# A change to a kernel

A Trainium2 kernel in Tile. Each change is traced through the code before it is run; then its result is given, and at the end why.

## The reference

~~~python
import numpy as np
import jax
import jax.numpy as jnp
def _softmax(x, axis=-1):
    return jax.nn.softmax(x, axis=axis)
def _gelu(x):
    return jax.nn.gelu(x, approximate=True)
def _silu(x):
    return jax.nn.silu(x)
def _sigmoid(x):
    return jax.nn.sigmoid(x)
def _layernorm(x, axis=-1, eps=1e-05):
    m = jnp.mean(x, axis=axis, keepdims=True)
    v = jnp.var(x, axis=axis, keepdims=True)
    return (x - m) / jnp.sqrt(v + eps)
def _scatter_add(tgt, idx, src, axis=0):
    return tgt.at[idx].add(src)
def _segment_sum(src, seg, n):
    return jax.ops.segment_sum(src, seg, n)
kernel_name = 'mk_adaln_d1_jaxref_r4_0a29e5'
def setup_inputs(seed: int=0):
    np.random.seed(seed)
    _w = jnp.asarray
    def _L0_attn_setup():
        import jax, jax.numpy as jnp
        import numpy as np
        B, C, L = (64, 128, 1024)
        key = jax.random.key(seed)
        x = jax.random.normal(key, (B, C, L), dtype=jnp.float32)
        return {'x': x}
    _L0_attn_in = _L0_attn_setup()
    def _L0_ffn_setup():
        import jax, jax.numpy as jnp
        import numpy as np
        D_MODEL = 1024
        D_FF = 2752
        key = jax.random.key(seed)
        k1, k2, k3, k4 = jax.random.split(key, 4)
        x = jax.random.normal(k1, (2, 512, D_MODEL), dtype=jnp.float32)
        W_gate = jax.random.normal(k2, (D_FF, D_MODEL), dtype=jnp.float32) * D_MODEL ** (-0.5)
        W_up = jax.random.normal(k3, (D_FF, D_MODEL), dtype=jnp.float32) * D_MODEL ** (-0.5)
        W_down = jax.random.normal(k4, (D_MODEL, D_FF), dtype=jnp.float32) * D_FF ** (-0.5)
        return {'x': x, 'W_gate': W_gate, 'W_up': W_up, 'W_down': W_down}
    _L0_ffn_in = _L0_ffn_setup()
    _L0_c = _w((lambda *s: np.random.randn(*s).astype(np.float32) * 0.05)(2, 1024))
    _L0_wmod = _w((lambda *s: np.random.randn(*s).astype(np.float32) * 0.05)(1024, 6 * 1024) * 1024 ** (-0.5))
    _d = {'L0_attn_x': _L0_attn_in['x'], 'L0_ffn_W_gate': _L0_ffn_in['W_gate'], 'L0_ffn_W_up': _L0_ffn_in['W_up'], 'L0_ffn_W_down': _L0_ffn_in['W_down'], 'L0_c': _L0_c, 'L0_wmod': _L0_wmod}
    _x0 = _d['L0_attn_x']
    _d['L0_attn_x'] = jax.random.normal(jax.random.fold_in(jax.random.key(seed), 1), (2, 2048, 1024), dtype=_x0.dtype)
    del _x0
    return _d
def reference(L0_attn_x, L0_ffn_W_gate, L0_ffn_W_up, L0_ffn_W_down, L0_c, L0_wmod):
    def _L0_attn_ref(x):
        import jax, jax.numpy as jnp
        import numpy as np
        B, C, L = (64, 128, 1024)
        b, c, l = x.shape
        q = jnp.transpose(x, (2, 0, 1))
        scale = jnp.asarray(c, x.dtype) ** 0.5
        scores = jnp.einsum('lnc,lmc->lnm', q, q) / scale
        prob = jax.nn.softmax(scores, axis=-1)
        msg = jnp.einsum('lnm,lmc->lnc', prob, q)
        return x + jnp.transpose(msg, (1, 2, 0))
    def _L0_ffn_ref(x, W_gate, W_up, W_down):
        import jax, jax.numpy as jnp
        import numpy as np
        D_MODEL = 1024
        D_FF = 2752
        out_shape = x.shape[:-1] + (W_down.shape[0],)
        xf = x.reshape(-1, x.shape[-1])
        up = jnp.einsum('td,fd->tf', xf, W_up)
        gate = jax.nn.silu(jnp.einsum('td,fd->tf', xf, W_gate))
        h = gate * up
        y = jnp.einsum('tf,df->td', h, W_down)
        return y.reshape(out_shape)
    x = L0_attn_x
    mod = (_silu(L0_c) @ L0_wmod).reshape(L0_c.shape[0], 6, 1, -1)
    sa, ca, ga, sb, cb, gb = (mod[:, 0], mod[:, 1], mod[:, 2], mod[:, 3], mod[:, 4], mod[:, 5])
    ga = (2 * (ga >= 0) - 1) * jnp.maximum(jnp.abs(ga), 0.25)
    gb = (2 * (gb >= 0) - 1) * jnp.maximum(jnp.abs(gb), 0.25)
    h = _layernorm(x, axis=-1) * (1 + ca) + sa
    x = x + ga * _L0_attn_ref(h)
    h = _layernorm(x, axis=-1) * (1 + cb) + sb
    x = x + gb * _L0_ffn_ref(h, L0_ffn_W_gate, L0_ffn_W_up, L0_ffn_W_down)
    return x
_drawn_inputs = setup_inputs
def setup_inputs(seed=0):
    import zlib
    import numpy as np
    out = dict(_drawn_inputs(seed))
    spreads = {}
    factors = {}
    for name, (base, spread) in spreads.items():
        noise = np.random.default_rng([zlib.crc32(name.encode()), seed]).standard_normal(out[name].shape)
        drawn = base * np.exp(spread * noise) if base else spread * noise
        out[name] = jnp.asarray(drawn.astype(out[name].dtype))
    for name, factor in factors.items():
        out[name] = (out[name] * factor).astype(out[name].dtype)
    return out
~~~

## The kernel

This version passes the check below. Parts that the changes do not touch are left out, as marked.

~~~python
from contextlib import ExitStack, contextmanager
import concourse.bass as bass
import concourse.tile as tile
from concourse import bass_isa, mybir
from concourse._compat import with_exitstack
F32 = mybir.dt.float32
F16 = mybir.dt.float16
I32 = mybir.dt.int32
AF = mybir.ActivationFunctionType
ALU = mybir.AluOpType
AX = mybir.AxisListType
PSUM = bass.MemoryType.PSUM
DRAM = bass.MemoryType.DRAM
P = 128
D = 1024
KB = D // P
# ... lines 17 to 23 left out
KH = KD // 2
TU = 256
# ... lines 26 to 41 left out
    (14, 5, False, (('+', 0, 0),)),
    (8, 2, False, (('-', 3, 3), ('-', 5, 5), ('s', 3),)),
    (0, 0, False, (('+', 1, 1),)),
    (16, 4, False, ()),
    (11, 5, True, (('+', 0, 0), ('-', 5, 5),)),
    (20, 4, False, (('-', 4, 4), ('h', 4, 3, 1, 0),)),
    (1, 2, False, (('-', 2, 2),)),
    (24, 1, False, (('+', 5, 5),)),
    (4, 5, True, (('c', 3),)),
    (23, 3, False, (('c', 4),)),
    (13, 2, False, (('-', 3, 3),)),
    (18, 5, False, (('+', 2, 2), ('s', 2),)),
    (21, 1, True, (('-', 3, 3), ('+', 4, 4), ('s', 3),)),
    (5, 3, False, ()),
    (15, 2, False, (('-', 0, 0), ('+', 4, 4), ('s', 0),)),
    (19, 3, False, (('-', 1, 1), ('h', 1, 0, 1, 1),)),
    (22, 0, False, (('+', 5, 5), ('r', 4, 4), ('h', 5, 2, 0, 0), ('h', 4, 3, 0, 1),)),
)
G_LEFT = (
    ('e', 13, 1, 1), ('e', 12, 4, 1), ('e', 17, 10, 1), ('o', 't', 12, '-', 0), ('e', 15, 't', 1),
    ('o', 0, 0, '+', 1), ('o', 12, 12, '-', 0), ('o', 't', 0, '-', 10), ('e', 2, 't', 1), ('o', 't', 12, '+', 9),
    ('e', 11, 't', 1), ('o', 't', 2, '-', 0), ('e', 21, 't', -1), ('o', 16, 10, '+', 11), ('e', 10, 16, -1),
    ('o', 16, 9, '-', 16), ('o', 10, 10, '+', 12), ('o', 't', 10, '-', 8), ('e', 14, 't', -1), ('o', 8, 0, '-', 8),
    ('o', 't', 8, '-', 9), ('e', 9, 't', -1), ('o', 9, 9, '-', 13), ('e', 24, 9, -1), ('o', 9, 9, '+', 15),
    ('o', 't', 9, '-', 11), ('e', 6, 't', -1), ('o', 0, 4, '+', 0), ('e', 3, 0, 1), ('o', 't', 0, '-', 16),
    ('e', 8, 't', -1), ('o', 't', 5, '+', 0), ('e', 16, 't', -1), ('o', 15, 15, '+', 16), ('o', 16, 1, '-', 16),
    ('e', 1, 16, 1), ('o', 13, 13, '-', 15), ('o', 15, 15, '+', 12), ('o', 't', 3, '+', 13), ('e', 18, 't', 1),
    ('o', 't', 13, '-', 7), ('e', 20, 't', -1), ('o', 't', 13, '-', 2), ('e', 7, 't', 1), ('o', 3, 3, '+', 2),
    ('o', 't', 3, '-', 16), ('e', 4, 't', 1), ('o', 7, 6, '+', 7), ('e', 25, 7, 1), ('o', 2, 2, '-', 14),
    ('e', 23, 2, -1), ('o', 6, 6, '+', 2), ('o', 't', 6, '-', 4), ('e', 5, 't', -1), ('o', 14, 14, '-', 7),
    ('o', 't', 15, '+', 14), ('e', 22, 't', 1), ('o', 14, 13, '-', 14), ('e', 0, 14, -1), ('o', 't', 5, '-', 14),
    ('e', 19, 't', -1),
)
G_RIGHT = (
    ('e', 9, 0), ('e', 24, 1), ('e', 16, 2), ('e', 19, 3), ('e', 23, 4), ('e', 25, 5), ('e', 26, 6), ('e', 4, 7),
    ('o', 't', 7, '-', 4), ('e', 7, 't'), ('o', 't', 4, '-', 5), ('e', 21, 't'), ('o', 5, 5, '-', 7), ('e', 5, 5),
    ('o', 5, 1, '+', 5), ('e', 12, 5), ('o', 't', 1, '-', 0), ('e', 14, 't'), ('o', 't', 6, '-', 7), ('e', 18, 't'),
    ('o', 8, 0, '-', 2), ('e', 8, 8), ('o', 't', 8, '-', 5), ('e', 3, 't'), ('o', 5, 0, '-', 5), ('e', 2, 5),
    ('o', 't', 8, '-', 6), ('e', 10, 't'), ('o', 2, 2, '+', 6), ('o', 6, 4, '-', 6), ('e', 6, 6),
    ('o', 't', 6, '+', 5), ('e', 17, 't'), ('o', 't', 8, '-', 7), ('e', 1, 't'), ('o', 7, 3, '+', 7), ('e', 20, 7),
    ('o', 't', 4, '-', 7), ('e', 0, 't'), ('o', 't', 2, '-', 7), ('e', 22, 't'), ('o', 't', 7, '-', 0),
    ('e', 11, 't'), ('o', 't', 7, '-', 1), ('e', 15, 't'), ('o', 1, 1, '-', 8), ('o', 't', 1, '-', 3),
    ('e', 13, 't'),
)
# ... lines 86 to 92 stand in the diff
    nc = tc.nc
    V, S, G, T, Q = nc.vector, nc.scalar, nc.gpsimd, nc.tensor, nc.sync
    const = ctx.enter_context(tc.tile_pool(name="const", bufs=1))
    small = ctx.enter_context(tc.tile_pool(name="small", bufs=2))
    tmp = ctx.enter_context(tc.tile_pool(name="tmp", bufs=2))
    evp = ctx.enter_context(tc.tile_pool(name="evp", bufs=2))
    wp = ctx.enter_context(tc.tile_pool(name="wp", bufs=5))
    dr = ctx.enter_context(tc.tile_pool(name="dr", bufs=1, space=DRAM))
    ps = ctx.enter_context(tc.tile_pool(name="ps", bufs=2, space=PSUM))
    def ct(shape, name, dt=F32):
        return const.tile(shape, dt, tag=name, name=name)
    big = ct([P, 3, KB * 2 * TU], "big")
    hbt = ct([P, 8 * 4 * TU], "hbt")
    H = ct([P, NF + 1, 2, TU], "H")
    rot = ct([P, 2 * KH * TU], "rot")
    mix = ct([P, 4 * D + 3 * 2 * TU], "mix")
    wt = mix[:, 0:2 * D].bitcast(F16).rearrange("p (a b c d) -> p a b c d", a=2, b=2, c=KB)
    hp = mix[:, 2 * D:3 * D].bitcast(F16).rearrange("p (a b c) -> p a b c", a=2, b=2)
    bct = ct([P, 2, 2, TU], "bct")
    rot16 = rot.bitcast(F16).rearrange("p (s h k c) -> p s h k c", s=2, h=2, k=KH)
    zt = big[:, 2].rearrange("p (k n c) -> p k n c", k=KB, n=2)
    made = [x[1] for x in G_RIGHT if x[0] == "e"]
    hb16 = hbt.bitcast(F16).rearrange("p (o h k c) -> p o h k c", o=16, h=2, k=2)
    rb16 = rot.bitcast(F16).rearrange("p (o h k c) -> p o h k c", o=10, h=2, k=2)
    hk16 = H[:, KD].rearrange("p n c -> p (n c)").bitcast(F16).rearrange("p (h k c) -> p h k c", h=2, k=2)
    homes = [hb16[:, i] for i in range(16)] + [rb16[:, i] for i in (5, 6, 7, 8, 9, 0, 1, 2, 3, 4)] + [hk16]
    def right_of(o):
        return homes[made.index(o)]
    def plain_of(k, n):
        return right_of(G_PLAIN[2 * k + n])
    def place(i):
        return mix[:, 3 * D + i * 2 * TU:3 * D + (i + 1) * 2 * TU]
    flat = lambda t: t.rearrange("p a b -> p (a b)")
    def xtile(u):
        return big[:, u % 2].rearrange("p (k n c) -> p k n c", k=KB, n=2)
    ident = ct([P, P], "ident")
    index = tmp.tile([P, P], F32, tag="acc", name="index", bufs=1)
    V.memset(index[:, 0:1], 0.0)
    one = ct([P, 1], "one")
    V.memset(one, 1.0)
    for n in (1, 2, 4, 8, 16, 32, 64):
        V.tensor_single_scalar(index[:, n:2 * n], index[:, 0:n], float(n), ALU.add)
    at_p = ps.tile([P, 1], F32, tag="st", name="at_p")
    T.matmul(at_p, index[0:1, :], one[0:1], start=True, stop=True)
# ... lines 137 to 139 left out
    V.memset(ones, 1.0 / D)
    pick = ct([P, 34], "pick")
    V.memset(pick, 0.0)
    V.memset(pick[:, 2:3], 1.0 / D)
# ... lines 144 to 160 left out
    def top(col):
        a = small.tile([P, 1], F32, tag="p2g", name="p2g", bufs=3)
# ... lines 163 to 171 left out
    def sumsq(src, col):
        n = src.shape[-1] * (src.shape[-2] if src.ndim > 2 else 1)
        j = evp.tile([P, D], BF16, tag="junk", name="junk", bufs=1) if n <= D else mix[:, 4 * D:].bitcast(BF16)
# ... lines 175 to 179 left out
    def rsqrt(dst, v, shape, pool, tag):
# ... lines 181 to 183 left out
        for o in range(0, n, P):
            V.reciprocal(dst[:, o:min(n, o + P)], s[:, o:min(n, o + P)])
        V.scalar_tensor_tensor(s, v, EPS, dst, ALU.add, ALU.mult)
        V.scalar_tensor_tensor(s, s, -0.5, dst, ALU.mult, ALU.mult)
        V.scalar_tensor_tensor(dst, s, 1.5, dst, ALU.add, ALU.mult)
# ... lines 189 to 198 left out
    craw = small.tile([P, KB, 2], F32, tag="craw", name="craw", bufs=1)
# ... lines 200 to 210 left out
    slots_x = [hbt[:, i * 2 * D:(i + 1) * 2 * D].rearrange("p (k c) -> p k c", k=2) for i in range(4)]
    slots.insert(3, mix[:, 0:2 * D].rearrange("p (k c) -> p k c", k=2))
    last_load = [None]
    def mod_load(j, kk, slots):
        wm = slots[kk % len(slots)]
        last_load[0] = Q.dma_start(wm, wmod[2 * kk * P:(2 * kk + 2) * P, j * D:(j + 1) * D].rearrange("(k p) e -> p k e", p=P))
# ... lines 217 to 224 left out
    def mod_row(j, pm, E=S):
        row = evp.tile([P, 512], F32, tag="ev", name=f"row{j}", bufs=3)
# ... lines 227 to 245 left out
    def mod_section(j, slots, tag):
        pm = ps.tile([P, 512], F32, tag=tag, name=f"pm{j}")
        for kk in range(KB // 2):
            mod_mul(pm, kk, mod_load(j, kk, slots))
            yield
# ... lines 251 to 257 left out
    hpf = mix[:, 2 * D:3 * D]
    xnat = [t.rearrange("p (c e) -> p c e", c=2) for r in (hbt, big[:, 1], rot)
            for t in (r[:, i * 2 * D:(i + 1) * 2 * D] for i in range(r.shape[-1] // (2 * D)))]
# ... lines 261 to 303 left out
    def z_of(E, s, n, c):
        src, dst = x_tiles(s)[n][:, c], z_tiles(s)[n][:, c]
        r, nb = toks[:, s, 0, n, c:c + 1], nbs[:, s % 2, n, c:c + 1]
        if E is S:
            S.activation(dst, src, AF.Identity, scale=r, bias=nb)
        else:
            E.tensor_scalar(dst, src, r, nb, ALU.mult, ALU.add)
# ... lines 311 to 323 left out
    def x_turned(dst, k, pz, E):
        d = dst[:, k].rearrange("p n (c t) -> p n c t", c=NC)
# ... lines 326 to 332 left out
    def square(s, n, c):
        zq = wp.tile([P, 2 * KH * P], F16, tag="w", name="zq").bitcast(F32)[:, 0:D]
# ... lines 335 to 395 left out
    dgu = {(p, i): dr.tile([P, 2 * min(2, NF - 2 * p) * 4 * P], F16, tag=f"dgu{p}_{i}", name=f"dgu{p}_{i}")
# ... lines 397 to 399 left out
    dq = {(q, j): dr.tile([P, 2 * NL], F16, tag=f"dq{q}_{j}", name=f"dq{q}_{j}") for q in range(NQ) for j in range(13)}
# ... lines 401 to 403 left out
    dwd = {(m, i): dr.tile([P, 2 * KH * P], F16, tag=f"dwd{m}_{i}", name=f"dwd{m}_{i}")
# ... lines 405 to 424 left out
    class Pair:
        def __init__(self, p, slots, base=None):
# ... lines 427 to 429 left out
            self.sq = small.tile([P, 4 if base is None else 2], F32, tag="sqp", name="sqp", bufs=3)
            self.w = {}
        def load(self, blocks=(0, 2, 3, 1)):
            for i in blocks:
                mark["load"] = Q.dma_start(self.q[i], gu_src(self.p)[:, i])
        def sums(self, i):
            sumsq(self.q[i], self.sq[:, i:i + 1])
        def sums_of_two(self, i):
            sumsq(self.base[:, 2 * i * self.n:2 * (i + 1) * self.n], self.sq[:, i:i + 1])
        def scale_start(self):
            c = small.tile([P, 1], F32, tag="sqc", name="sqc")
            V.tensor_reduce(c, self.sq, AX.X, ALU.max)
            return bound(c)
        def scale_end(self, pa):
            pow2_end(pa, self.s, inv_gu[:, self.p:self.p + 1])
        def scale(self):
            self.scale_end(laid_out(self.scale_start()))
        def scale_of_top(self, a):
            pow2_of(a, self.s, inv_gu[:, self.p:self.p + 1])
        def inv(self):
            V.tensor_scalar(inv_f[:, self.p:self.p + 1], inv_gu[:, self.p:self.p + 1], mods["inv_h"], None, ALU.mult)
        def block(self, i):
            w = self.w[i] = wtile(2 * self.n, "wq")
            split(w[:, 0:self.n], w[:, self.n:], self.q[i], self.s, on_pool=i % 2 == 1 and self.p == 1)
            self.store(i, w)
        def high(self, i, on_pool):
            w = self.w[i] = wtile(2 * self.n, "wq")
            high(w[:, 0:self.n], self.q[i], self.s, on_pool)
        def low(self, i):
            w = self.w[i]
            V.scalar_tensor_tensor(w[:, self.n:], self.q[i], self.s, w[:, 0:self.n], ALU.mult, ALU.subtract)
        def store(self, i, w):
            Q.dma_start(dgu[self.p, i], w)
    class Feed:
        def __init__(self, u):
            pairs_of = lambda p: [(dgu[p, i], 2 * min(2, NF - 2 * p) * 4 * P) for i in range(4)]
            self.items = [(dq[q, j], 2 * NL) for q in GROUPS[u] for j in range(13)]
            self.items += [x for p in as_is(u) for x in pairs_of(p)] + [(dgl, 2 * D)]
            self.w = []
            self.ahead()
        def ahead(self):
            while self.items and len(self.w) < AHEAD:
                src, n = self.items.pop(0)
                w = wtile(n, "wg")
                Q.dma_start(w, src)
                self.w.append(w)
        def take(self):
# ... lines 477 to 483 stand in the diff
    AHEAD = 4
    READY = 3
    def scales_of_groups():
        V.tensor_tensor(s_q[:, 0], s_gu[:, 0:NP:2], s_gu[:, 1:NP:2], ALU.min)
# ... lines 488 to 494 stand in the diff
        regs.append(more.pop(0))
        use = lambda x: [r for r in (x[1:3] + x[4:5] if x[0] == "o" else x[2:3]) if r != "t"]
        ends = {}
        for at, x in enumerate(G_LEFT):
            for r in use(x):
                if r < 16:
                    ends[r // 2] = at
        def load(q, i):
            pair, up = G_ROWS[i // 2]
            Q.dma_start(regions[i], gu_src(2 * q + pair)[:, 2 * up + i % 2])
        at_of = {r: i for i, (r, *_) in enumerate(G_STEPS)}
        starts = {}
# ... lines 507 to 524 stand in the diff
                    if to == "t":
                        last = dst
                else:
                    _, r, src, sign = x
                    ns += 1
                    w = place(ns % 5).bitcast(F16).rearrange("p (h f c) -> p h f c", h=2, f=2)
                    s = s_q[:, int(sign < 0), q:q + 1]
                    split(w[:, 0], w[:, 1], reg(src), s)
                    j = at_of[r]
                    Q.dma_start(dq[q, j // 2][:, j % 2 * NL:(j % 2 + 1) * NL], w.rearrange("p h f c -> p (h f c)"))
                for i, e in ends.items():
                    if e == at and nxt is not None:
                        load(nxt, i)
                if x[0] == "e":
                    yield
    spare = hbt[:, KB * 2 * TU:]
    def four(base, n=D):
        return [base[:, i * n:(i + 1) * n] for i in range(4)]
    Hf = H.rearrange("p a n c -> p (a n c)")
    HT = 2 * TU
    PLACE = {2: spare, 3: mix[:, 0:4 * D], 4: Hf[:, 12 * HT:20 * HT], 5: mix[:, 0:4 * D], 6: Hf[:, 12 * HT:20 * HT],
             7: mix[:, 0:4 * D], 8: Hf[:, 14 * HT:22 * HT], 9: mix[:, 0:4 * D], 10: Hf[:, 18 * HT:22 * HT]}
    class Down:
        def __init__(self):
            n = self.n = KH * P
            self.q = [rot[:, i * n:(i + 1) * n] for i in range(4)]
            self.place = [spare[:, i * n:(i + 1) * n].bitcast(F16).rearrange("p (g h c) -> p g h c", g=2, h=2)
                          for i in range(3)]
            self.at, self.w = 0, {}
        def load(self, m, blocks):
            for i in blocks:
                Q.dma_start(self.q[i], wd[m][:, i])
        def sums(self, i):
            if i == 0:
                self.sq = small.tile([P, 2], F32, tag="sqd", name="sqd")
            sumsq(rot[:, 2 * i * self.n:2 * (i + 1) * self.n], self.sq[:, i:i + 1])
        def scale_start(self):
            c = small.tile([P, 1], F32, tag="sqc", name="sqc")
            V.tensor_reduce(c, self.sq, AX.X, ALU.max)
            return bound(c)
        def scale_of_top(self, m, a):
            pow2_of(a, s_wd, inv_wd[:, m:m + 1])
        def src(self, i):
            return self.q[{3: 1, 5: 0, 6: 3, 7: 2, **PLAIN}[i]].rearrange("p (g c) -> p g c", g=2)
        def highs(self, ids):
            for i in ids:
                self.w[i] = self.place[self.at % 3]
                self.at += 1
                high(self.w[i][:, :, 0], self.src(i), s_wd, False)
        def lows(self, m, ids):
            for i in ids:
                w = self.w.pop(i)
                V.scalar_tensor_tensor(w[:, :, 1], self.src(i), s_wd, w[:, :, 0], ALU.mult, ALU.subtract)
                Q.dma_start(dwd[m, i], w.rearrange("p g h c -> p (g h c)"))
    def prep_wd_last():
        r, r1 = [spare[:, i * D:(i + 1) * D] for i in range(2)]
# ... lines 581 to 583 left out
        yield
# ... lines 585 to 587 left out
        s = small.tile([P, 1], F32, tag="s_wl", name="s_wl", bufs=1)
        scale_of(sq, s, inv_wd[:, 4:5])
        V.tensor_scalar(gbt, mods[5], inv_wd[:, 4:5], None, ALU.mult)
        yield
# ... lines 592 to 595 left out
        yield
    class LeftOver:
        r = hpf
        def load(self):
            Q.dma_start(self.r, wgl)
# ... lines 601 to 605 left out
        def high(self, a):
# ... lines 607 to 609 left out
            w = self.w = wtile(2 * D, "wl0")
            high(w[:, 0:D], self.r, s, False)
        def low(self):
            V.scalar_tensor_tensor(self.w[:, D:], self.r, self.s, self.w[:, 0:D], ALU.mult, ALU.subtract)
            Q.dma_start(dgl, self.w)
    def mod_b_shift():
        mx = small.tile([P, 1], F32, tag="mx1", name="mx1", bufs=1)
# ... lines 617 to 637 left out
    def prep(u):
        xt, z = xtile(u), zt
        def load(q):
            Q.dma_start(xt[:, q:q + 2].rearrange("p k n c -> p (k n c)"), xT[u][:, q * 2 * TU:(q + 2) * 2 * TU])
        load(0)
# ... lines 643 to 647 left out
        for q in range(0, KB, 2):
            if q + 2 < KB:
                load(q + 2)
            for k in range(q, q + 2):
                V.tensor_tensor(zf[:, k], xf[:, k], nb[1], ALU.add)
                V.tensor_tensor(zf[:, k], zf[:, k], nb[0], ALU.mult)
                yield
        new_acc = lambda: tmp.tile([P, 2 * TU], F32, tag="acc", name="acc", bufs=1)
        def total(acc, name):
            t = tmp.tile([P, 2 * TU], F32, tag="o", name=name, bufs=3)
            G.partition_all_reduce(t, acc, P, bass_isa.ReduceOp.add)
            S.activation(t, t, AF.Copy, scale=1.0 / D)
            return t
        acc = new_acc()
        for q in range(KB):
            o = tmp.tile([P, 2, TU], F32, tag="o", name="o", bufs=3)
# ... lines 664 to 666 left out
            yield
# ... lines 668 to 670 left out
            yield
        mean = total(acc, "mean")
        yield
        acc = new_acc()
        for q in range(KB):
# ... lines 676 to 678 left out
            else:
                sq = tmp.tile([P, 2 * TU], F32, tag="o", name="sq", bufs=3)
                S.activation(sq, zf[:, q], AF.Square)
                E.tensor_tensor(acc, acc, sq, ALU.add)
            yield
        pv = total(acc, "var")
        yield
        r2 = tmp.tile([P, 2 * TU], F32, tag="r2", name="r2")
        rsqrt(r2, pv, [P, 2 * TU], tmp, "r2")
        yield
        r2 = r2.rearrange("p (n c) -> p n c", n=2)
        for n in range(2):
            for q in range(KB):
# ... lines 692 to 694 left out
                if q % 2:
                    yield
    class Second:
# ... lines 698 to 703 left out
        def load(self, q):
            Q.dma_start(self.x[:, q:q + 2].rearrange("p k n c -> p (k n c)"), xT[1][:, q * 2 * TU:(q + 2) * 2 * TU])
# ... lines 706 to 710 left out
        def y_start(self, qs):
            for q in qs:
                o = self.o[q] = tmp.tile([P, 2, TU], F32, tag="o", name="o", bufs=3)
                for n in range(2):
                    S.activation(o[:, n], zt[:, q, 0], AF.Identity, scale=alpha[:, n, 0, q:q + 1], bias=beta[:, n, q:q + 1])
        def y_end(self, qs):
            for q in qs:
                o = self.o.pop(q)
# ... lines 719 to 721 left out
                if q == 0:
                    self.acc = tmp.tile([P, 2 * TU], F32, tag="acc", name="acc", bufs=1)
                else:
                    V.tensor_tensor(self.acc, self.xf[:, 0] if q == 1 else self.acc, self.xf[:, q], ALU.add)
        def total(self, name):
            t = self.t = tmp.tile([P, 2 * TU], F32, tag="r2", name=name)
            G.partition_all_reduce(t, self.acc, P, bass_isa.ReduceOp.add)
        def mean(self):
            S.activation(self.t, self.t, AF.Copy, scale=1.0 / D)
# ... lines 731 to 733 left out
        def squares(self, qs):
            for q in qs:
                if q == 0:
                    sq = self.acc = tmp.tile([P, 2 * TU], F32, tag="acc", name="acc", bufs=1)
                else:
                    sq = self.o[q] = tmp.tile([P, 2 * TU], F32, tag="o", name="sq", bufs=3)
                S.activation(sq, self.zf[:, q], AF.Square)
        def add(self, qs):
            for q in qs:
                V.tensor_tensor(self.acc, self.acc, self.o.pop(q), ALU.add)
        def root(self):
            self.s = tmp.tile([P, 2 * TU], F32, tag="o", name="rs", bufs=3)
# ... lines 746 to 756 left out
        def rest(self):
            self.total("var")
            yield
            self.mean()
            self.root()
            self.r = tmp.tile([P, 2 * TU], F32, tag="r2", name="r2")
            yield
            for i in range(7):
                self.rsqrt(i)
                if i in (1, 3, 6):
                    yield
            for n in range(2):
                for q in range(KB):
# ... lines 770 to 772 left out
                    if q % 2:
                        yield
    def first_y(between):
# ... lines 776 to 778 left out
        out_tile = lambda: tmp.tile([P, 2, TU], F32, tag="o", name="o", bufs=3)
# ... lines 780 to 799 left out
        mean = evp.tile([P, 512], F32, tag="ev", name="mean", bufs=3)[:, 0:P]
# ... lines 801 to 809 left out
    def first_dev(pm, between):
        nb = 2 * TU // P
        pv = ps.tile([P, P], F32, tag="st", name="pvar")
        for q in range(KB):
            V.tensor_tensor(zf0[:, q], xf0[:, q], pm, ALU.subtract)
            sq = (evp.tile([P, 2, TU], F32, tag="ev", name="sqe", bufs=3).rearrange("p n c -> p (n c)") if q % 2 else
                  tmp.tile([P, 2 * TU], F32, tag="o", name="sq", bufs=3))
# ... lines 817 to 839 left out
    def right_gu(u):
        regs = [zt[:, 2 * k:2 * k + 2, n] for k in range(4) for n in range(2)]
        if u > 1:
            regs.append(tmp.tile([P, 2 * TU], F32, tag="acc", name="reg", bufs=1).rearrange("p (k c) -> p k c", k=2))
        last = None
        for x in G_RIGHT:
# ... lines 846 to 848 left out
            if x[0] == "o":
                _, to, a, sign, b = x
                dst = (tmp.tile([P, 2 * TU], F32, tag="o", name="sum", bufs=3).rearrange("p (k c) -> p k c", k=2)
                       if to == "t" else regs[to])
                V.tensor_tensor(dst, reg(a), reg(b), ALU.add if sign == "+" else ALU.subtract)
                if to == "t":
                    last = dst
            else:
# ... lines 857 to 859 left out
                yield
    hb0 = hbt[:, 0:KB * 2 * TU].bitcast(F16).rearrange("p (h k c) -> p h k c", h=2, k=KB)
    late = []
    def gu_plain(p, tick, asq):
# ... lines 864 to 867 left out
        for at, i in enumerate((0, 2, 1, 3) if p == 0 else range(4)):
            m, kh = i // 2, i % 2
            w = pairs[p].w.pop(i).rearrange("p (h f k c) -> p h f k c", h=2, f=nf, k=4)
            fkj = [(f, k, j) for f in range(nf) for k in range(4) for j in range(3)]
            if p == 0 and i < 3:
                fkj.sort(key=lambda t: (0, 1 if i == 2 else 3, 2)[t[2]])
# ... lines 874 to 877 left out
            if kh and m == 0:
                for f in range(nf):
                    pt["s", f] = evp.tile([P, 2, TU], F32, tag="ev", name="silp", bufs=3)
# ... lines 881 to 885 left out
            tick(at)
    def gu_as_is(p, take, asq, tick):
# ... lines 888 to 891 left out
        for i in range(4):
# ... lines 893 to 901 left out
            if kh:
                for f in range(nf):
                    if m == 0:
                        sil = evp.tile([P, 2, TU], F32, tag="ev", name="silp", bufs=3)
# ... lines 906 to 911 left out
    def run_gen(g):
        return next(g, 0) != 0
    gbw = ct([P, KB, 2], "gbw")
    gbt = ct([P, KB, 2], "gbt")
    def gu_group(q, take, asq, tick):
# ... lines 917 to 919 left out
        e.append(evp.tile([P, 2, TU], F32, tag="ev", name="e", bufs=3))
        for at, (r, a, first, reads) in enumerate(G_STEPS):
            if at % 2 == 0:
                w2 = take().rearrange("p (t h f k c) -> p t h f k c", t=2, h=2, f=2, k=2)
            w, right = w2[:, at % 2], right_of(G_OPERAND[r])
# ... lines 925 to 929 left out
            for x in reads:
# ... lines 931 to 934 left out
                elif x[0] == "h":
                    _, u, s, pair, n = x
                    p = 2 * q + pair
                    mark["vec"] = V.scalar_tensor_tensor(H[:, 2 * p:2 * p + 2, n], e[u], inv, e[s], ALU.mult, ALU.mult)
                else:
                    sign, src, dst = x
                    in0, in1 = (acc[a], e[src]) if sign == "r" else (e[src], acc[a])
                    mark["vec"] = V.tensor_tensor(e[dst], in0, in1, ALU.add if sign == "+" else ALU.subtract)
            tick(at)
        for p in (2 * q, 2 * q + 1):
            sumsq(H[:, 2 * p:2 * p + 2].rearrange("p f n c -> p (f n c)"), asq[:, p:p + 1])
    def gu_left_over(u, w, asq, between=lambda: None):
# ... lines 947 to 953 left out
                             stop=k == KB - 1 and j == 2, skip_group_check=True)
        between()
        inv = inv_f[:, NP + 1:NP + 2]
        sl = place(0).rearrange("p (n c) -> p n c", n=2)
        up = evp.tile([P, 2, TU], F32, tag="ev", name="up", bufs=3)
        S.activation(sl[0:FT], pl[0:FT], AF.Silu, scale=inv[0:FT])
        S.activation(up[0:FT], pl[FT:P], AF.Copy, scale=inv[FT:P])
        V.memset(asq[:, NP + 1:NP + 2], 0.0)
        V.tensor_tensor(H[0:FT, NF], up[0:FT], sl[0:FT], ALU.mult)
        sumsq(H[0:FT, NF].rearrange("p n c -> p (n c)"), asq[0:FT, NP + 1:NP + 2])
    def unit(u, side, nxt):
        xt = xtile(u)
        asq = small.tile([P, NP + 2], F32, tag="asq", name="asq")
        sc = [small.tile([P, 1], F32, tag=f"sA{i}", name=f"sA{i}") for i in range(2)]
        iv = [small.tile([P, 1], F32, tag=f"iA{i}", name=f"iA{i}") for i in range(2)]
        def close_scale(i, lo, hi):
            c = small.tile([P, 1], F32, tag="cm", name="cm")
            V.tensor_reduce(c, asq[:, lo:hi], AX.X, ALU.max)
            pow2_from_sumsq(c, sc[i], iv[i])
        hq = {(i, n): H[:, KH * i:KH * (i + 1), n] for i in range(2) for n in range(2)}
        b11, b12, b21, b22 = hq[0, 0], hq[0, 1], hq[1, 0], hq[1, 1]
        CH = ((0, 4), (4, 7), (7, 10))
        def right_dn(si):
            i = DN_STEPS[si][1]
            dst = rot16[:, si % 2]
            for lo, hi in CH:
                c = lambda t: t[:, lo:hi]
                if i == 5:
                    V.tensor_tensor(c(b11), c(b12), c(b11), ALU.subtract)
                if i == 6:
                    V.tensor_tensor(c(b11), c(b22), c(b11), ALU.subtract)
                if i == 7:
                    V.tensor_tensor(c(b12), c(b22), c(b12), ALU.subtract)
                if i == 4:
                    V.tensor_tensor(c(b21), c(b21), c(b11), ALU.subtract)
                src = c({1: b11, 5: b11, 6: b11, 2: b21, 7: b12, 3: b22, 4: b21}[i])
                mark["lo", si] = split(dst[:, 0, lo:hi], dst[:, 1, lo:hi], src, sc[0])
                mark["hi", si] = mark["hi"]
        wd_last = prep_wd_last()
        taken = 0
        def tick(at=None, more=True):
            nonlocal taken
            taken += 1
            if "vec" not in mark:
# ... lines 998 to 1004 stand in the diff
        at_build = None
        if u == 0:
            for p in range(NP + 1):
                def tick(i):
                    if p == 0:
                        first_tick(i)
                    else:
                        later_tick(p, i, asq, sc[0], iv[0], lambda: right_dn(0))
                gu_plain(p, tick, asq)
        else:
            feed = feeds.pop(u)
# ... lines 1016 to 1022 stand in the diff
                for _ in at_build[0]:
                    pass
                at_build = None
            close_scale(0, 0, NP)
            gu_as_is(NP, feed.take, asq, lambda: tick(more=u == 1))
        if u == 0:
            gu_left_over(u, left.w, asq, between=beside_left_over)
            in_text.close()
            in_order.close()
            side = second.rest()
        else:
            right_dn(0)
            gu_left_over(u, feed.take(), asq)
        close_scale(1, NP, NP + 2)
        @contextmanager
        def behind(si):
            with tc.issue_after(mark["lo", si].ins), tc.issue_after(mark["hi", si].ins):
                yield
        if u == 0:
            with behind(0):
                for m in range(KB):
                    V.tensor_scalar(gbw[:, m], mods[5][:, m], inv_wd[:, m % 4:m % 4 + 1], None, ALU.mult)
                next(wd_last)
        cA = small.tile([P, KB, 2], F32, tag="cA", name="cA")
        cB = small.tile([P, KB, 2], F32, tag="cB", name="cB")
        V.tensor_scalar(cA, gbw, iv[0], None, ALU.mult)
        if u:
            V.tensor_scalar(cB, gbt, iv[1], None, ALU.mult)
        acc = {(a, h): ps.tile([P, 2, TU], F32, tag=a, name=f"d{a}{h}") for a in "XYZ" for h in range(2)}
        def add_to(a, h, j, m, n):
            V.scalar_tensor_tensor(xt[:, m, n], acc[a, h][:, j], cA[:, m, n:n + 1], xt[:, m, n], ALU.mult, ALU.add)
        TO = {0: ("12", "21", "22"), 1: ("22",), 2: ("12",), 3: ("11",), 4: ("22",), 5: ("12",), 6: ("21",)}
        seen = set()
        for si, (a, i) in enumerate(DN_STEPS):
            if si + 1 < 7:
                right_dn(si + 1)
            else:
                for f in range(2):
                    n = FT if f else P
                    split(hp[0:n, f, 0], hp[0:n, f, 1], H[0:n, KD + f].rearrange("p n c -> p (n c)"), sc[1][0:n])
                S.copy(hp[FT:P, 1, 0], hp[0:FT, 1, 1])
            for mm in range(4):
                h, j = mm // 2, mm % 2
                w = wtile(2 * KH * P, f"wd{i}_{mm}")
                Q.dma_start(w, dwd[mm, i])
                w = w.rearrange("p (g h k c) -> p g h k c", g=2, h=2, k=KH // 2)
                for k in range(KH):
                    for jj, (wa, ha) in enumerate(PARTS):
                        T.matmul(acc[a, h][:, j], w[:, k // 5, wa, k % 5], rot16[:, si % 2, ha, k], start=(a, h) not in seen,
                                 stop=k == KH - 1 and jj == 2, skip_group_check=True)
                        seen.add((a, h))
            for h in range(2):
                for to in TO[si]:
                    for j in range(2):
                        add_to(a, h, j, 2 * h + j + 4 * (to[0] == "2"), int(to[1] == "2"))
            if u == 0 and si < 2:
                with behind(si + 1):
                    next(wd_last)
                    if si == 0:
# ... lines 1082 to 1087 stand in the diff
                        for _ in range(5):
                            run_gen(side)
                if si == READY:
                    for _ in side:
                        pass
                if si >= READY:
# ... lines 1094 to 1099 stand in the diff
            pB = ps.tile([P, 2 * TU], F32, tag="XZ"[m % 2], name="pB")
            for i, (k, wa, ha) in enumerate(LAST):
                T.matmul(pB, wt[:, k, wa, m, :], hp[:, k, ha, :], start=i == 0, stop=i == len(LAST) - 1)
            for n in range(2):
                V.scalar_tensor_tensor(xt[:, m, n], pB[:, n * TU:(n + 1) * TU], cB[:, m, n:n + 1], xt[:, m, n],
                                       ALU.mult, ALU.add)
            if nxt is not None:
                run_gen(nxt)
            if nxt is None and m > 3:
                Q.dma_start(out[u][:, m:m + 1], xt[:, m:m + 1].rearrange("p m n c -> p m (n c)"))
            elif m % 2:
                Q.dma_start(out[u][:, m - 1:m + 1], xt[:, m - 1:m + 1].rearrange("p m n c -> p m (n c)"))
    def first_tick(i):
        if i == 0:
            for k, b in enumerate((0, 2, 1, 3)):
                pairs[0].store(b, first_w[b])
                second.load(2 * k)
        if i == 1:
            w5.append(mod_load(5, 3, slots[5:6]))
        if i == 2:
            pairs[1].scale_end(laid_out(bounds[1]))
            pairs[1].inv()
            for b in range(2):
                pairs[1].block(b)
            late.pop(0)()
        if i == 3:
            for b in range(2, 4):
                pairs[1].block(b)
            for b in range(2):
                pairs[2].sums_of_two(b)
            top(epst)
        if i > 1:
            steps_of(5, w5, (i - 2,))
    T_WD = {9 * m + 4: m for m in range(4)}
    LOADS = {}
    SUMS = {4 * q - 7 + b: ((q, b),) for q in range(3, NP) for b in range(2)} | {34: ((NP, 0), (NP, 1))}
    for q in (4, 5, 6, 7, 9):
        LOADS.update({4 * (q - 3) + b + 1: (q, (b,)) for b in range(4)})
    LOADS.update({21: (8, (3,)), 22: (8, (0,)), 23: (8, (1,)), 24: (8, (2,)),
                  31: (10, (0, 1)), 32: (10, (2, 3))})
    Z = {4: (0, 1), 5: (2, 3), 6: (4, 5), 7: (6, 7)}
    Y0 = {7: (0,), 8: (1,), 9: (2,), 14: (3,), 15: (4,), 16: (5,), 17: (6,), 18: (7,)}
    Y1 = {8: (0,), 9: (1,), 14: (2,), 15: (3,), 16: (4,), 17: (5,), 18: (6,), 23: (7,)}
    SUB = {26: (0, 1), 27: (2,), 32: (3, 4), 33: (5,), 34: (6,), 35: (7,)}
    SQ = {27: (0, 1), 28: (2,), 33: (3, 4), 34: (5,), 35: (6,), 36: (7,)}
    ADD = {28: (1,), 32: (2,), 34: (3, 4), 35: (5,), 36: (6,), 37: (7,)}
    def load_of(q, bs):
        if q not in pairs:
            pairs[q] = Pair(q, None, PLACE[q])
        pairs[q].load(bs)
    def later_tick(p, i, asq, s_h, inv_h, right):
# ... lines 1151 to 1155 left out
        if t == 4:
            down.load(0, range(4))
        elif t in T_WD:
            down.load(T_WD[t], (0,))
# ... lines 1160 to 1170 left out
        if asqs and (i == 3 or t == 40):
            asqs.pop()()
# ... lines 1173 to 1175 left out
        if 4 < t <= 4 * NP:
# ... lines 1177 to 1180 left out
            if t == 35:
                left.load()
# ... lines 1183 to 1202 left out
        second.squares(SQ.get(t, ()))
        if t == 38:
            left.sums()
        if t == 39:
            tops["left"] = top(left.scale_start())
        if t == 40:
            left.high(tops.pop("left"))
        if t == 41:
            left.low()
        if t == 6:
            row_of(5)
        if t == 8:
            mod_put(5, pts[5])
            gate(mods[5])
        if t == 41:
            c = small.tile([P, 1], F32, tag="cm", name="cm")
            V.tensor_reduce(c, asq[:, 0:NP], AX.X, ALU.max)
            tops["h"] = top(bound(c))
        if t == 42:
            pow2_of(tops.pop("h"), s_h, inv_h)
        if t == 43:
            right()
        if i == 1:
            late.pop(0)()
        if t == 4:
            pairs[2].scale_of_top(tops.pop(2))
            pairs[2].inv()
        if i == 3 and p + 2 <= NP:
            pairs[p + 2].scale_of_top(tops.pop(p + 2))
            pairs[p + 2].inv()
        for d, m in wd_at:
            if d == 5:
                down.scale_of_top(m, tops.pop("wd"))
        if t in T_WD and t > 4:
            down.load(T_WD[t], (1, 2, 3))
        if t in (4, 5):
            steps_of(5, w5, (t - 2,))
        if t == 7:
            turn_of(5)
    def beside_left_over():
        for f in late:
            f()
    tops = {}
    w5 = []
# ... lines 1247 to 1252 stand in the diff
    in_order.enter_context(tc.manual_schedule(engines={mybir.EngineType.SP}))
    in_text = ExitStack()
    in_text.enter_context(tc.manual_schedule(engines={getattr(mybir.EngineType, e) for e in ENGINES}))
    for g in range(4):
        x_load(g)
    w0, w1 = [mod_load(0, kk, slots[0:4]) for kk in range(2)], []
    stats(0, 0)
    stats(0, 1)
    for k in range(KB):
        x_turned(xtile(0), k, x_turn(x_tiles(0), k), S)
    root(0)
    pms, rows, pts = {}, {}, {}
    def steps_of(j, ws, kks):
        if 0 in kks:
            pms[j] = ps.tile([P, 512], F32, tag="st" if j in (0, 1, 5) else "Z", name=f"pm{j}")
        for kk in kks:
            mod_mul(pms[j], kk, ws[kk])
    def row_of(j, E=S):
        rows[j] = mod_row(j, pms[j], E)
    def turn_of(j):
        pts[j] = mod_turn(j, rows[j], "st" if j in (0, 1, 5) else "Z")
    for g in range(NU - 1):
        def between():
            if g == 2:
                steps_of(0, w0, (2, 3))
            if g == 5:
                steps_of(1, w1, (0, 1))
        x_step(g, between)
        if g + 4 < NU:
            x_load(g + 4)
        if g == 0:
            w0 += [mod_load(0, kk, slots[0:4]) for kk in (2, 3)]
        if g == 1:
            steps_of(0, w0, (0, 1))
        if g in (2, 3):
            w1 += [mod_load(1, kk, slots[0:4]) for kk in (2 * g - 4, 2 * g - 3)]
        if g == 3:
            row_of(0)
        if g == 4:
            turn_of(0)
    w2 = [mod_load(2, kk, slots_x) for kk in range(4)]
    last_step(NU - 1, lambda: steps_of(1, w1, (2, 3)))
    w3 = [mod_load(3, kk, slots[0:4]) for kk in range(4)]
    row_of(1, V)
# ... lines 1297 to 1320 left out
    row = evp.tile([P, 512], F32, tag="ev", name="srow", bufs=3)
    S.copy(row, sums_ps)
    dummy = small.tile([P, 1], F32, tag="dum", name="dum", bufs=1)
# ... lines 1324 to 1329 left out
    for i, (t, f) in enumerate(((Sz[:, :, 0], a1[:, :, 0]), (Sz[:, :, 1], a1[:, :, 1]), (Zz[:, 0, 0], aa[:, 0, 0]),
                                (Zz[:, 1, 1], aa[:, 1, 1]), (Zz[:, 0, 1], aa[:, 0, 1]), (Zz[:, 1, 0], aa[:, 1, 0]))):
        j = min(i, 4)
        V.scalar_tensor_tensor(hk(t), pq[:, :, 2 * j:2 * j + 2], float(D), hk(f), ALU.mult, ALU.mult)
# ... lines 1334 to 1348 left out
    pairs[0].load()
# ... lines 1350 to 1360 left out
    pairs[1] = Pair(1, four(rot))
    pairs[1].load()
# ... lines 1363 to 1378 left out
    pairs[2].load()
# ... lines 1380 to 1382 left out
    pairs[3].load(range(4))
    rs = evp.tile([P, 512], F32, tag="ev", name="rs", bufs=3)[:, 0:P]
# ... lines 1385 to 1431 left out
def layouts(L0_attn_x, L0_ffn_W_gate, L0_ffn_W_up, L0_ffn_W_down, L0_c, L0_wmod):
# ... lines 1433 to 1442 left out
    wgl = A(np.concatenate([w[n:].reshape(FT, KB, P).transpose(2, 1, 0) for w in (gate, up)], axis=2).reshape(P, D))
    dT = down.T
    d6 = dT[:KD * P].reshape(2, KH, P, 2, 4, P).transpose(4, 2, 3, 0, 1, 5)
    return dict(
# ... lines 1447 to 1452 left out
        wd20=A(dT[KD * P:n].reshape(P, D)),
        wd21=A(dT[n:].reshape(FT, D)),
# ... lines 1455 to 1457 left out
def kernel(**inputs):
# ... lines 1459 to 1472 left out
    return np.ascontiguousarray(o.reshape(2, NTOK, D))
~~~

## The check

Each version is built for the chip and then run in the instruction-level simulator with its race detector on. The run must end, and the outputs must be finite and agree with the reference within bounds. A version can fail by a data race, a semaphore race, a deadlock, NaN or inf, wrong values, a read of memory that it has not written, or a refusal by the build. The simulator fills memory that was never written with NaN and refuses most reads of bytes that still belong to an earlier tile. Tile gives a tile its slot at its first write; tiles of one tag take their slots in the order in which the code first writes them, while other ready work may be reordered; a deadlock over slots is found when the kernel is built. The race detector takes semaphore waits and drains, with what follows from them, as order. Queue order serves between TensorE's matmuls and transposes, except in the row-tile case below; on another engine it does not order a compute instruction's write after an earlier compute instruction's read, whatever the distance. It also counts as data races, when nothing orders them, two engines on one PSUM bank and 32-partition quadrant, reads included; two matmuls from different row tiles of one tiling mode into one bank and quadrant; and two Pool instructions in which different Q7 cores both read or both write the same 16 partitions, the cores being counted from each operand's start partition. A wait on an engine's compute instruction covers its earlier compute instructions. Most reads of SBUF or PSUM bytes last written under another tensor's name are refused, padding included.

## Change 1, to the kernel above

~~~diff
--- before.py
+++ after.py
@@ -86,7 +86,7 @@
 G_OPERAND = (0, 1, 2, 3, 4, 5, 6, 7, 8, 9, 10, 11, 12, 13, 14, 15, 16, 17, 18, 19, 6, 5, 20, 21, 22, 23)
 G_PLAIN = (9, 24, 16, 19, 23, 25, 26, 4)
 G_ROWS = ((0, 0), (1, 1), (1, 0), (0, 1))
-G_PIECES = ((0, 1, 2, 5, 6, 9, 15, 16, 19, 20), (3, 7, 12, 17, 18, 22, 25))
+G_PIECES = ((0, 1, 2, 5, 9, 13, 16, 19), (3, 7, 12, 17, 18, 22, 25))
 PARTS = ((0, 0), (0, 1), (1, 0))
 @with_exitstack
 def adaln_kernel(ctx, tc, x, xT, wgp, wg20, wgl, wd, wd20, wd21, wmod, cT, out, nunits=NU):
@@ -477,7 +477,7 @@
             w = self.w.pop(0)
             self.ahead()
             return w
-    MADE = {1: (0, 1, 2), 2: (3, 4)}
+    MADE = {1: (0, 1, 2, 3), 2: (4,)}
     GROUPS = {u: tuple(q for v in range(1, u) for q in MADE.get(v, ())) for u in range(NU)}
     def as_is(u):
         return [2 * q + i for q in range(NQ) if q not in GROUPS[u] for i in range(2)] + [NP]
@@ -488,7 +488,8 @@
         V.tensor_single_scalar(s_q[:, 1], s_q[:, 0], -1.0, ALU.mult)
         V.tensor_tensor(inv_q, inv_f[:, 0:NP:2], inv_f[:, 1:NP:2], ALU.max)
     def build(groups):
-        regions = [spare[:, i * D:(i + 1) * D] for i in range(4)] + [rot[:, i * D:(i + 1) * D] for i in range(4)]
+        regions = [t[:, i * D:(i + 1) * D] for t, i in ((spare, 2), (rot, 0), (spare, 3), (rot, 1), (rot, 2), (spare, 0),
+                                                        (spare, 1), (rot, 3))]
         halves = lambda t: [t[:, i * 2 * TU:(i + 1) * 2 * TU].rearrange("p (f c) -> p f c", f=2) for i in range(2)]
         regs = [t.rearrange("p (f h c) -> p f h c", f=2, h=2)[:, :, h] for t in regions for h in range(2)]
         more = halves(rot[:, 4 * D:5 * D]) + halves(hpf)
@@ -507,18 +508,24 @@
         for at, x in enumerate(G_LEFT):
             for r in use(x):
                 starts.setdefault(r // 2, at)
-        for i in sorted(range(8), key=lambda i: starts[i]):
+        firsts = sorted(range(8), key=lambda i: starts[i])
+        for i in firsts[:4]:
             load(groups[0], i)
         nt = ns = 0
         for q, nxt in zip(groups, groups[1:] + (None,)):
             last = None
             for at, x in enumerate(G_LEFT):
+                if q == groups[0] and at == starts[firsts[4]]:
+                    for i in firsts[4:]:
+                        load(q, i)
+                    yield
                 reg = lambda r: last if r == "t" else regs[r]
                 if x[0] == "o":
                     _, to, a, sign, b = x
                     if to == "t":
                         nt += 1
-                        dst = more[nt % 3]
+                        dst = (tmp.tile([P, 2 * TU], F32, tag="o", name="sum", bufs=3).rearrange("p (f c) -> p f c", f=2)
+                               if q == groups[0] and at < starts[firsts[4]] else more[nt % 3])
                     else:
                         dst = regs[to]
                     V.tensor_tensor(dst, reg(a), reg(b), ALU.add if sign == "+" else ALU.subtract)
@@ -998,7 +1005,7 @@
                 return
             with tc.issue_after(mark["vec"].ins), tc.issue_after(mark["act"].ins):
                 if at_build is not None:
-                    for _ in range(at_build[1]):
+                    for _ in range(at_build[1] + taken % 2 * (u == 1)):
                         run_gen(at_build[0])
                 if more and (at in G_PIECES[u > 2] or at is None and u == 1 and taken % 4):
                     run_gen(side)
@@ -1016,7 +1023,7 @@
             for q in GROUPS[u]:
                 gu_group(q, feed.take, asq, tick)
             if u in MADE:
-                at_build = build(MADE[u]), {1: 2, 2: 4}[u]
+                at_build = builds.pop(u) if u in builds else build(MADE[u]), {1: 2, 2: 4}[u]
             for p in as_is(u)[:-1]:
                 gu_as_is(p, feed.take, asq, tick)
             if at_build is not None:
@@ -1082,6 +1089,12 @@
                         V.tensor_scalar(cB, gbt, iv[1], None, ALU.mult)
                     else:
                         scales_of_groups()
+            if u == 0 and si == READY:
+                builds[1] = build(MADE[1])
+            if u == 0 and READY < si < 6:
+                with behind(si + 1):
+                    for _ in range(9 - si - READY):
+                        run_gen(builds[1])
             if nxt is not None:
                 if si < READY:
                     with behind(si + 1):
@@ -1094,6 +1107,8 @@
                     with behind(READY):
                         for _ in range((5, 6, 5, 5)[si - READY]):
                             run_gen(nxt)
+        if u == 0:
+            next(builds[1])
         if nxt is not None:
             feeds[u + 1] = Feed(u + 1)
         for m in range(KB):
@@ -1247,6 +1262,7 @@
     asqs = []
     down, left, second = Down(), LeftOver(), Second()
     feeds = {}
+    builds = {}
     bounds = {}
     pairs = {0: Pair(0, four(H[:, 12:20].rearrange("p a n c -> p (a n c)")))}
     in_order = ExitStack()
~~~

### Trace

1. The diff, hunk by hunk:
   - `G_PIECES[0]` goes from ten tick positions to eight.
   - `MADE` becomes `{1: (0,1,2,3), 2: (4,)}`, which alters `GROUPS`, `as_is`, `Feed.items` and the use of `dq`.
   - `regions` in `build` is permuted over `spare` and `rot`.
   - The first loads are split in two. There is one extra yield, and early sums go to a `tmp` tile of tag "o" (bufs=3).
   - `tick` runs `2 + taken % 2` pieces in unit 1.
   - `unit` takes a started generator from `builds`.
   - Unit 0 creates that generator at si=3, runs pieces at si=4 and 5, and runs one more after the loop.
   - `builds = {}` is added.

2. `G_PIECES[0]` is read only by `at in G_PIECES[u > 2]` to run `side`. Unit 2 now has four groups of eight positions, 32, against 30 before. The side generator is also run at `si < READY` and drained by `for _ in side: pass` at si=3. A different pace changes position only, and the drain still precedes `nxt`. This closes.

3. Does the new `MADE` keep producer and consumer paired?
   - `GROUPS[1]` is (), so unit 1 takes all pairs as they are.
   - `GROUPS[2]` is (0,1,2,3) and `GROUPS[3]` is (0,1,2,3,4). `as_is(2)` is [8,9,10].
   - `Feed(2)` lists dq[0..3, 0..12], then dgu for 8, 9 and 10, then `dgl`. Unit 2 takes groups, then `as_is`, in the same order.
   - dq[0..3] are written by the unit 1 build. It is drained by `for _ in at_build[0]: pass` before `gu_as_is(NP, ...)`, and `Feed(2)` is made later in unit 1. dq[4] is written in unit 2 and read from `Feed(3)`.
   - `("dq", q, j)` tiles exist for every q in NQ. Every DRAM read has its writer earlier in the text.

4. Region order. `use` gives these first positions: register 1 at 0 (region 0), 4 at 1 (region 2), 10 at 2 (region 5), 12 at 3 (region 6), 9 at 9 (region 4), 2 at 11 (region 1). Regions 7 and 3 come later, at registers 15 and 7. So `firsts[:4]` = 0,2,5,6 and `starts[firsts[4]]` = 9. The new list maps region 0 to spare 2, 2 to spare 3, 5 to spare 0 and 6 to spare 1. Regions 4, 1, 7 and 3 map to rot 2, 0, 3 and 1. All eight places are distinct, and the early four are exactly `spare`.

5. Does any op before position 9 touch a register not loaded? Positions 0 to 8 use 1, 4, 10, 12, 0 and t. They lie in regions 0, 2, 5 and 6. Register 16 (the first half of `rot[:, 4*D:]`) is first written at 13. At 9 the four rot regions are loaded before the sum reads register 9. Every region's last use is after position 9, so `load(nxt, i)` cannot precede its first load. The reads are covered.

6. Is `spare` free during unit 0's down phase? `Down.place` and `prep_wd_last` use it. Down work belongs to the `later_tick` phase. `next(wd_last)` runs before the loop and at si=0 and 1, three times in all, ahead of the first build piece at si=4. `nxt` writes operands: `G_PLAIN` is the first eight entries of `made`, hence `hb16[0..7]`, the first half of `hbt`. The test in `right_gu` for u=1 is in left-out lines. Yet register 8 exists only for `u > 1`, and `('o', 8, ...)` would fail for u=1, so the sums cannot run there. The old unit 1 build used `spare` beside those operands too. Tile orders the overlaps on `hbt` by access. `spare` holds nothing live.

7. How far does the early generator go? At si=4, `9-4-3` = 2 pieces; at si=5, 1; after the loop, 1. They cover position 0, position 1, position 2, then positions 3 and 4. The rot loads at position 9 come in unit 1, after unit 0's last `rot16` read in the text. Unit 1's `right_dn(0)` writes rot after the drain. No rot overlap is left untracked.

8. Do `place` writes hit `wt` or `hp`, which `LAST` still reads? ns=1..4 gives place(1) to place(4), floats 3D+512 to 3D+2560 = 5632, the size of `mix`. `wt` ends at 2D and `hp` at 3D. Sums into `hpf` through `more[1]` and `more[2]` occur only from position 9 on, in unit 1, since earlier temporaries go to tag "o". The junk of `sumsq` at `mix[:, 4*D:]` and `sl = place(0)` are earlier in unit 0, or later than unit 1's drain. These close.

9. Scales: `s_q` is written by `scales_of_groups()` in the `else` branch of the `si < 2` block, ahead of si=4. `s = s_q[:, sign, q]` is thus written before its first read.

10. Can tag "o" deadlock? A sum is written and read inside one generator piece: position 3 then 4, position 7 then 8. None is held over a yield. `second.rest()` is drained at si=3. Beside unit 1's build, `prep` can hold `mean` plus one `sq`, two of three slots; some `prep` lines are left out. In unit 2 the count is the same. The sum's readers follow at once, and slots are given in text order, so nothing that frees a slot waits on a later sum as printed.

11. Operands: the tile is [P,512] viewed as f=2, c=256. Registers are halves of [P,1024] viewed as f=2, h=2, c=256, so the shapes match. All are fp32 SBUF on VectorE, starting at partition 0. The tag already had this size, so SBUF does not grow.

12. Edges: `behind(si + 1)` at si=4 and 5 needs marks 5 and 6. `right_dn(si+1)` has set both at the head of the iteration. These edges point to earlier instructions, so no cycle forms. The build's own `split` overwrites `mark["hi"]`, but `right_dn` copies it immediately after its own split. The final bare `next(builds[1])` cannot meet exhaustion after 4 of over 100 pieces.

13. Is the position-9 write to rot by DMA ordered after matmul reads of `rot16`? Both are views of tile `rot`, and Tile emits the waits from the access history. The Trainium skill's DMA page demands a completion semaphore wait between dependent DMAs; Tile generates these for `dq` and the regions too.

14. Unit 2: after four groups, `spare` and rot operands are dead. The remaining pairs 8 and 9 use `plain_of`, in the first half of `hbt`. The single-group build has `nxt` None, so it makes no reload. 27 pieces at four per tick, with the drain, finish it. `gu_group(3)` writes H[12..15], clear of `hk16` at H[KD], which later groups already respect in unit 3. Numerics for group 3 in unit 2 use the scheme already used in unit 3.

15. Weighing: no step left a fault. The riskiest access is the early DMA into `spare` during unit 0's down phase. It is closed by `wd_last` finishing at si=1 and by plain operands living in `hb16[0..7]`. Residual doubt lies in left-out lines of `right_gu` and `prep`. The forecast is a pass.

Verdict before the run: it passes the check (chance of passing: 85 in 100).

### Result

The version passed the check.

## Why change 1 passed

A near version produced NaN or inf:

~~~text
NonfiniteError: rot_78 has 494 nan elements, 1.507568359375%
~~~

From that version to this one:

~~~diff
--- before.py
+++ after.py
@@ -509,5 +509,6 @@
             for r in use(x):
                 starts.setdefault(r // 2, at)
-        for i in sorted(range(8), key=lambda i: starts[i]):
+        firsts = sorted(range(8), key=lambda i: starts[i])
+        for i in firsts[:4]:
             load(groups[0], i)
         nt = ns = 0
@@ -515,4 +516,8 @@
             last = None
             for at, x in enumerate(G_LEFT):
+                if q == groups[0] and at == starts[firsts[4]]:
+                    for i in firsts[4:]:
+                        load(q, i)
+                    yield
                 reg = lambda r: last if r == "t" else regs[r]
                 if x[0] == "o":
@@ -520,5 +525,6 @@
                     if to == "t":
                         nt += 1
-                        dst = more[nt % 3]
+                        dst = (tmp.tile([P, 2 * TU], F32, tag="o", name="sum", bufs=3).rearrange("p (f c) -> p f c", f=2)
+                               if q == groups[0] and at < starts[firsts[4]] else more[nt % 3])
                     else:
                         dst = regs[to]
@@ -1088,5 +1094,5 @@
             if u == 0 and READY < si < 6:
                 with behind(si + 1):
-                    for _ in range(3):
+                    for _ in range(9 - si - READY):
                         run_gen(builds[1])
             if nxt is not None:
@@ -1102,4 +1108,6 @@
                         for _ in range((5, 6, 5, 5)[si - READY]):
                             run_gen(nxt)
+        if u == 0:
+            next(builds[1])
         if nxt is not None:
             feeds[u + 1] = Feed(u + 1)
~~~

The easiest thing to break was `rot`. The generator now starts at si=4, where `right_dn(5)` has already filled `rot16[:, 1]` for the matmuls of si=5.

The near version issued all eight region loads in its first piece, four of them into `rot`. Its first sum went to `more[1]`, a half of `hpf`, at si=5, before `hp` is filled there at si=6, so that write did no harm. The loads cover 4096 of the 5120 floats of `rot`, so they overwrite the first 1536 of the 2560 floats of slot 1. Tile orders such accesses as written, so the next matmuls read fp32 weights as fp16.

The message fits. 494 at 1.507568359375% gives 32768 elements, one [128, 256] matmul operand. Low halves of fp32 words, about half the elements, carry an all-ones fp16 exponent about once in 32, or roughly 1.6%. The message names no instruction, so the exact matmul is only likely.

This version calls `for i in firsts[:4]`, and those regions are all in `spare`. Sums before position 9 go to tag "o": the fourth piece now runs after the loop, where a sum into `hpf` would overwrite the `hp` operands that `LAST` reads. The `rot` loads wait for `at == starts[firsts[4]]`. Pieces end at positions 0, 1, 2, 4 and 8, so a sixth piece would issue those loads. `range(9 - si - READY)` gives 2 + 1 pieces, and the later `next(builds[1])` makes four. The loads therefore come in unit 1. The deciding rule comes from the code.

On a chip. No chip run of this version is shown, and a pass in the simulator leaves that open.

The trace in hindsight. The forecast was right. Steps 4, 5 and 7 decided it: the early four regions are exactly `spare`, positions 0 to 8 need no other, and the `rot` loads come after unit 0's last `rot16` read.

Step 8 is right that `more[1]` and `more[2]` are `hpf`: `regs.append(more.pop(0))` takes the first half of `rot[:, 4 * D:5 * D]` as register 16, so only `more[0]` of the three left lies in `rot`.

Step 6 leaned on left-out lines of `right_gu` and `prep_wd_last`, and step 10 on left-out lines of `prep`. The pass settles these doubts about `spare` and tag "o" for the simulator.

To carry over. When a generator is started earlier, beside another user of its buffer, count the pieces run there and list what each one writes, scratch included. Operands already written for the next step must not be among those bytes.
